# A change to a kernel

A Trainium2 kernel in raw Bass. Each change is traced through the code before it is run; then its result is given, and at the end why.

## The inputs

The reference program's inputs, by name, type and shape:

~~~text
x: float32 [128, 32, 512]
itok_B_0_23: int32 [128]
itok_B_0_7: int32 [128]
L0_cond_W: float32 [512, 512]
L0_cond_b: float32 [512]
L0_cond_lora_As: float32 [32, 512, 16]
L0_cond_lora_Bs: float32 [32, 16, 512]
L0_ffn_W_gate: float32 [1376, 512]
L0_ffn_W_up: float32 [1376, 512]
L0_ffn_W_down: float32 [512, 1376]
L1_cond_W: float32 [512, 512]
L1_cond_Wr: float32 [8, 512]
L1_cond_A: float32 [8, 16, 512]
L1_cond_B: float32 [8, 512, 16]
L1_ffn_W_base: float32 [512, 512]
L1_ffn_b_base: float32 [512]
L1_ffn_W_router: float32 [8, 512]
L1_ffn_A: float32 [8, 16, 512]
L1_ffn_B: float32 [8, 512, 16]
~~~

## The kernel

This version passes the check below.

~~~python
from contextlib import ExitStack
import concourse.bass as bass
from concourse import mybir
F32 = mybir.dt.float32
F32R = mybir.dt.float32r
I32 = mybir.dt.int32
ALU = mybir.AluOpType
ACT = mybir.ActivationFunctionType
AXX = mybir.AxisListType.X
P = 128
TOK = 512
LANG_BIAS = 5.0
SCALING = 2.0
DMA_INC = 16
class Count:
    def __init__(self, sem, step=1):
        self.sem, self.step, self.value = sem, step, 0
    def next(self):
        self.value += self.step
        return (self.sem, self.value)
    def mark(self):
        return (self.sem, self.value)
class Queue:
    def __init__(self):
        self.items = []
    def wait(self, *marks):
        for sem, value in marks:
            self.items.append(lambda e, sem=sem, value=value: e.wait_ge(sem, value))
    def do(self, emit, count=None):
        if count is None:
            self.items.append(emit)
            return None
        mark = count.next()
        self.items.append(lambda e: emit(e).then_inc(count.sem, count.step))
        return mark
    def replay(self, engine):
        for item in self.items:
            item(engine)
def build(nc, x, slots, langs, w0, b0, ab_table, w_gate, w_up, w_down, wb1, rhs2, ra1, b2t, b1, out):
    n_tiles, KC, _, _ = x.shape
    D = KC * P
    DFF = w_gate.shape[2]
    FCH = [min(P, DFF - j) for j in range(0, DFF, P)]
    NF = len(FCH)
    n_batch = slots.shape[0] * slots.shape[1]
    SEQ = n_tiles * TOK // n_batch
    R = 16
    GB = P // R
    GT = GB * SEQ
    NG = TOK // GT
    E = P // R
    LH = E + E * R
    TC = TOK // P
    n_lang_cols = n_tiles * TC
    at = [(nc.sbuf_base + 31) // 32 * 32]
    def region(nbytes):
        start = at[0]
        at[0] += (nbytes + 31) // 32 * 32
        return start
    def sb(name, shape, dt, offset):
        return nc.alloc_sbuf_tensor_at(name, [P] + list(shape), dt, offset=offset)
    W = 4
    GU = [4 * KC * f * W for f in FCH]
    gu_region = region(sum(GU))
    work_region = region(57344)
    act_region = region(2 * 2 * KC * TOK * W)
    raw_region = region(2 * KC * TOK * W)
    res_region = region(KC * TOK * W)
    stage_region = region(2 * TOK * W)
    const_region = at[0]
    act_hi = [sb(f"act_hi{s}", [KC, TOK], F32R, act_region + s * 2 * KC * TOK * W) for s in range(2)]
    act_lo = [sb(f"act_lo{s}", [KC, TOK], F32R, act_region + (2 * s + 1) * KC * TOK * W) for s in range(2)]
    raw = [sb(f"raw{s}", [KC, TOK], F32, raw_region + s * KC * TOK * W) for s in range(2)]
    res = [sb(f"res{m}", [TOK], F32, res_region + m * TOK * W) for m in range(KC)]
    stage = [sb(f"stage{s}", [TOK], F32, stage_region + s * TOK * W) for s in range(2)]
    gu_at = [gu_region + sum(GU[:j]) for j in range(NF)]
    gu_w = [sb(f"gate_up{j}", [4, KC, FCH[j]], F32R, gu_at[j]) for j in range(NF)]
    o = [work_region]
    def work(name, shape, dt):
        n = W
        for s in shape:
            n *= s
        h = sb(name, shape, dt, o[0])
        o[0] += (n + 31) // 32 * 32
        return h
    ab = [work(f"ab{g}", [2 * D], F32) for g in range(NG)]
    a_hi = work("a_hi", [NG, KC, P], F32R)
    a_lo = work("a_lo", [NG, KC, P], F32R)
    w0_hi = work("w0_hi", [KC, D], F32R)
    w0_lo = work("w0_lo", [KC, D], F32R)
    b_hi = [work(f"b_hi{s}", [NG, D], F32R) for s in range(2)]
    b_lo = [work(f"b_lo{s}", [NG, D], F32R) for s in range(2)]
    lh_hi = [work(f"lh_hi{s}", [TOK], F32R) for s in range(2)]
    lh_lo = [work(f"lh_lo{s}", [TOK], F32R) for s in range(2)]
    assert o[0] <= work_region + 57344
    w0_raw = sb("w0_raw", [KC, D], F32, res_region)
    c_out = [sb(f"c_out{s}", [TOK], F32, res_region + s * TOK * W) for s in range(2)]
    h_masked = sb("h_masked", [TOK], F32, res_region + 2 * TOK * W)
    o[0] = work_region
    s_buf = [work(f"s_buf{s}", [TOK], F32) for s in range(2)]
    h_hi = [work(f"h_hi{s}", [TOK], F32R) for s in range(2)]
    h_lo = [work(f"h_lo{s}", [TOK], F32R) for s in range(2)]
    down_at = o[0]
    down_hi = [work(f"down_hi{j}", [D], F32R) for j in range(NF)]
    down_lo = [work(f"down_lo{j}", [D], F32R) for j in range(NF)]
    assert o[0] <= work_region + 57344
    o[0] = gu_region
    wb1_sb = work("wb1", [KC, D + E * R], F32)
    rhs2_sb = work("rhs2", [KC, D + LH], F32)
    ra1_sb = work("ra1", [KC, LH], F32)
    b2_raw = work("b2_raw", [D], F32)
    m2_hi = work("m2_hi", [KC + 1, D], F32R)
    m2_lo = work("m2_lo", [KC + 1, D], F32R)
    ra2 = work("ra2", [KC + 1, LH], F32)
    b2_hi = work("b2_hi", [D], F32R)
    b2_lo = work("b2_lo", [D], F32R)
    GU_FREE = 7
    assert o[0] <= gu_at[GU_FREE]
    o[0] = gu_at[GU_FREE]
    lh = [work(f"lh{i}", [TC, LH], F32) for i in range(2)]
    hg = [work(f"hg{i}", [TC, E, R], F32) for i in range(2)]
    hg1t = work("hg1t", [TOK], F32)
    hg1_hi = [work(f"hg1_hi{s}", [TOK], F32R) for s in range(2)]
    hg1_lo = [work(f"hg1_lo{s}", [TOK], F32R) for s in range(2)]
    logit = work("logit", [TC, E], F32)
    top = work("top", [TC], F32)
    diff = work("diff", [TC, E], F32)
    expo = work("expo", [TC, E], F32)
    z_sum = work("z_sum", [TC], F32)
    z_inv = work("z_inv", [TC], F32)
    prob = work("prob", [TC, E], F32)
    greater = work("greater", [TC, E, E], F32)
    equal = work("equal", [TC, E, E], F32)
    rank = work("rank", [TC, E], F32)
    picked = work("picked", [TC, E], F32)
    p_sum = work("p_sum", [TC], F32)
    p_inv = work("p_inv", [TC], F32)
    gate = work("gate", [TC, E], F32)
    assert o[0] <= gu_region + sum(GU)
    o[0] = down_at
    raw.append(work("raw2", [KC, TOK], F32))
    hg2_hi = work("hg2_hi", [TOK], F32R)
    hg2_lo = work("hg2_lo", [TOK], F32R)
    o[0] = const_region
    ident = work("ident", [P], F32)
    own_batch = work("own_batch", [GT], F32)
    before = work("before", [E, E], F32)
    expert_i = work("expert_i", [E], I32)
    expert_f = work("expert_f", [E], F32)
    b0_sb = work("b0", [KC], F32)
    b1_sb = work("b1", [KC], F32)
    part_i = work("part_i", [1], I32)
    r_i = work("r_i", [1], I32)
    r_f = work("r_f", [1], F32)
    slot_i = work("slot_i", [n_batch // GB], I32)
    row_i = work("row_i", [n_batch // GB], I32)
    lang_i = work("lang_i", [n_lang_cols], I32)
    lang_f = work("lang_f", [n_lang_cols], F32)
    lang_hot = work("lang_hot", [n_lang_cols, E], F32)
    acc = [nc.alloc_psum_tensor(f"acc{m}", [P, TOK], F32) for m in range(KC)]
    ring = [nc.alloc_psum_tensor(f"ring{i}", [P, TOK], F32) for i in range(4)]
    c_dram = nc.dram_tensor("c_scratch", list(x.shape), F32, kind="Internal").ap()
    x2_dram = nc.dram_tensor("x2_scratch", list(x.shape), F32, kind="Internal").ap()
    def count(name, step=1):
        return Count(nc.alloc_semaphore(name), step)
    def dma_count(name):
        return count(name, DMA_INC)
    raw_in = [[dma_count(f"raw_in{s}_{k}") for k in range(KC)] for s in range(3)]
    res_in = [dma_count(f"res_in{m}") for m in range(KC)]
    res_out = [dma_count(f"res_out{m}") for m in range(KC)]
    w0_in = [dma_count(f"w0_in{k}") for k in range(KC)]
    stage_in = [dma_count(f"stage_in{s}") for s in range(2)]
    ab_in = [dma_count(f"ab_in{g}") for g in range(NG)]
    c_stored = [dma_count(f"c_stored{s}") for s in range(2)]
    slots_in = dma_count("slots_in")
    small_in = dma_count("small_in")
    late_in = [dma_count(f"late_in{i}") for i in range(4)]
    pe_acc = count("pe_acc")
    pe_ring = count("pe_ring")
    pe_down = count("pe_down")
    act_split = count("act_split")
    act_acc = count("act_acc")
    act_ring = count("act_ring")
    act_h = count("act_h")
    act_exp = count("act_exp")
    dve_split = count("dve_split")
    dve_acc = count("dve_acc")
    dve_ring = count("dve_ring")
    dve_h = count("dve_h")
    dve_chain = count("dve_chain")
    pool_const = count("pool_const")
    pool_w = count("pool_w")
    pe, act, dve, pool, sp = Queue(), Queue(), Queue(), Queue(), Queue()
    acc_free = [None] * KC
    ring_free = [None] * 4
    turn = [0]
    def take_ring():
        b = turn[0] % 4
        turn[0] += 1
        if ring_free[b] is not None:
            pe.wait(ring_free[b])
        return b
    def take_acc(m):
        if acc_free[m] is not None:
            pe.wait(acc_free[m])
    def mm(out_ap, lhs, rhs, start, stop, cnt=None):
        return pe.do(lambda e: e.matmul(out_ap, lhs, rhs, start=start, stop=stop, skip_group_check=True), cnt)
    def mm3(out_ap, w_hi, w_lo, v_hi, v_lo, start, stop, cnt=None):
        mm(out_ap, w_hi, v_hi, start, False)
        mm(out_ap, w_hi, v_lo, False, False)
        return mm(out_ap, w_lo, v_hi, False, stop, cnt)
    def copy(q, out_ap, in_ap, cnt=None):
        return q.do(lambda e: e.activation(out_ap, in_ap, ACT.Copy), cnt)
    def tt(q, out_ap, a, b, op, cnt=None):
        return q.do(lambda e: e.tensor_tensor(out_ap, a, b, op), cnt)
    def dma(q, dst, src, cnt):
        return q.do(lambda e: e.dma_start(dst, src), cnt)
    def plain(ap):
        return ap.bitcast(F32)
    raw_free = [[], [], []]
    unit_done = {}
    loaded, halves = {}, {}
    def raw_slot(u):
        return u % 2 if u < 2 * n_tiles else (u - 2 * n_tiles) % 3
    c_store_mark, x2_store_mark = {}, {}
    def load_unit(u, k_only=None):
        s = raw_slot(u)
        phase, t = divmod(u, n_tiles)
        src = (x, c_dram, x2_dram)[phase]
        if k_only in (None, 0):
            sp.wait(*raw_free[s])
            if phase == 1:
                sp.wait(*c_store_mark[t])
            if phase == 2:
                sp.wait(*x2_store_mark[t])
            loaded[u] = [None] * KC
        for k in (range(KC) if k_only is None else [k_only]):
            loaded[u][k] = dma(sp, raw[s][:, k, :], src[t, k], raw_in[s][k])
    def split_unit(u, ks=None):
        s, h = raw_slot(u), u % 2
        for k in (range(KC) if ks is None else ks):
            act.wait(loaded[u][k])
            if k == 0 and u >= 2:
                act.wait(unit_done[u - 2])
            hi = copy(act, act_hi[h][:, k, :], raw[s][:, k, :], act_split)
            dve.wait(hi)
            lo = tt(dve, act_lo[h][:, k, :], raw[s][:, k, :], plain(act_hi[h][:, k, :]), ALU.subtract, dve_split)
            halves.setdefault(u, [None] * KC)[k] = lo
        if u < 2 * n_tiles:
            raw_free[s] = [halves[u][KC - 1]] if halves[u][KC - 1] else []
    pool.do(lambda e: e.iota(part_i[:, :], [[0, 1]], base=0, channel_multiplier=1), pool_const)
    part_ready = pool_const.mark()
    pool.do(lambda e: e.memset(ident[:, :], 0.0), pool_const)
    pool.wait(pool_const.mark())
    ident_ready = pool.do(lambda e: e.affine_select(
        out=ident[:, :], in_=ident[:, :], compare_op=ALU.not_equal, fill=1.0, base=0,
        pattern=[[-1, P]], channel_multiplier=1), pool_const)
    slot_rows = slots.unsqueeze(1).to_broadcast([GB, R, n_batch // GB])
    dma(pool, slot_i[:, :], slot_rows, slots_in)
    dve.wait(part_ready)
    dve.do(lambda e: e.tensor_single_scalar(r_i[:, :], part_i[:, :], R - 1, ALU.bitwise_and), dve_chain)
    dve.wait(dve_chain.mark())
    dve.do(lambda e: e.tensor_copy(r_f[:, :], r_i[:, :]), dve_chain)
    dve.wait(dve_chain.mark())
    dve.wait(slots_in.mark())
    rows_ready = dve.do(lambda e: e.tensor_scalar(row_i[:, :], slot_i[:, :], float(R), r_f[:, 0:1],
                                                  ALU.mult, ALU.add), dve_chain)
    ab_free = [[] for _ in range(NG)]
    ab_ready = {}
    def gather(t):
        for g in range(NG):
            pool.wait(*ab_free[g])
            if t == 0:
                pool.wait(rows_ready)
            col = NG * t + g
            ab_ready[t, g] = pool.do(lambda e, g=g, col=col: e.indirect_dma_start(
                out=ab[g][:, :], out_offset=None, in_=ab_table,
                in_offset=bass.IndirectOffsetOnAxis(ap=row_i[:, col:col + 1], axis=0)), ab_in[g])
    a_ready, b_ready, lh_ready = {}, {}, {}
    def turn_a(t):
        s = t % 2
        for g in range(NG):
            pe.wait(ab_ready[t, g])
            if t == 0:
                pe.wait(ident_ready)
            b = take_ring()
            for k in range(KC):
                done = pe.do(lambda e, b=b, g=g, k=k: e.transpose(
                    ring[b][:, k * P:(k + 1) * P], ab[g][:, k * P:(k + 1) * P], ident[:, :]),
                    pe_ring if k == KC - 1 else None)
            act.wait(done)
            hi = copy(act, a_hi[:, g, :, :], ring[b][:, :].rearrange("p (k c) -> p k c", k=KC), act_split)
            dve.wait(hi)
            a_ready[t, g] = tt(dve, a_lo[:, g, :, :], ring[b][:, :].rearrange("p (k c) -> p k c", k=KC),
                               plain(a_hi[:, g, :, :]), ALU.subtract, dve_split)
            ring_free[b] = a_ready[t, g]
            hi = copy(act, b_hi[s][:, g, :], ab[g][:, D:2 * D], act_split)
            dve.wait(hi)
            b_ready[t, g] = tt(dve, b_lo[s][:, g, :], ab[g][:, D:2 * D], plain(b_hi[s][:, g, :]),
                               ALU.subtract, dve_split)
            ab_free[g] = [done, b_ready[t, g]]
    def lora_in(t):
        u, s = t, t % 2
        b = take_ring()
        for g in range(NG):
            pe.wait(a_ready[t, g])
            for k in range(KC):
                if g == 0:
                    pe.wait(halves[u][k])
                tok = slice(g * GT, (g + 1) * GT)
                done = mm3(ring[b][:, tok], a_hi[:, g, k, :], a_lo[:, g, k, :],
                           act_hi[u % 2][:, k, tok], act_lo[u % 2][:, k, tok], k == 0, k == KC - 1,
                           pe_ring if (g, k) == (NG - 1, KC - 1) else None)
        dve.wait(done)
        if t == 0:
            dve.wait(mask_ready)
        masked = dve.do(lambda e: e.scalar_tensor_tensor(
            out=h_masked[:, :].rearrange("p (g c) -> p g c", g=NG),
            in0=ring[b][:, :].rearrange("p (g c) -> p g c", g=NG), scalar=SCALING,
            in1=own_batch[:, :].unsqueeze(1).to_broadcast([P, NG, GT]), op0=ALU.mult, op1=ALU.mult), dve_ring)
        ring_free[b] = masked
        act.wait(masked)
        hi = copy(act, lh_hi[s][:, :], h_masked[:, :], act_split)
        dve.wait(hi)
        lh_ready[t] = tt(dve, lh_lo[s][:, :], h_masked[:, :], plain(lh_hi[s][:, :]), ALU.subtract, dve_split)
    def cond_base(t, m, k):
        mm3(acc[m][:, :], w0_hi[:, k, m * P:(m + 1) * P], w0_lo[:, k, m * P:(m + 1) * P],
            act_hi[t % 2][:, k, :], act_lo[t % 2][:, k, :], k == 0, False)
    c_slot_mark = [None, None]
    def cond_lora(t, m):
        s = t % 2
        for g in range(NG):
            tok = slice(g * GT, (g + 1) * GT)
            done = mm3(acc[m][:, tok], b_hi[s][:, g, m * P:(m + 1) * P], b_lo[s][:, g, m * P:(m + 1) * P],
                       lh_hi[s][:, tok], lh_lo[s][:, tok], False, g == NG - 1,
                       pe_acc if g == NG - 1 else None)
        o_slot = m % 2
        act.wait(done)
        if c_slot_mark[o_slot] is not None:
            act.wait(c_slot_mark[o_slot])
        acc_free[m] = act.do(lambda e: e.activation(c_out[o_slot][:, :], acc[m][:, :], ACT.Identity,
                                                    bias=b0_sb[:, m:m + 1]), act_acc)
        sp.wait(acc_free[m])
        c_slot_mark[o_slot] = dma(sp, c_dram[t, m], c_out[o_slot][:, :], c_stored[o_slot])
        c_store_mark.setdefault(t, [None, None])[o_slot] = c_slot_mark[o_slot]
        return done
    stage_free = [None, None]
    stage_turn = [0]
    gu_ready, down_ready = {}, {}
    def stage_weights(pieces):
        for kind, j in pieces:
            s = stage_turn[0] % 2
            stage_turn[0] += 1
            f = FCH[j]
            if stage_free[s] is not None:
                sp.wait(stage_free[s])
            if kind == "down":
                landed = dma(sp, stage[s][0:f, :], w_down[j * P:j * P + f, :], stage_in[s])
                view, hi, lo = stage[s][0:f, :], down_hi[j][0:f, :], down_lo[j][0:f, :]
            else:
                i = 0 if kind == "gate" else 2
                view = stage[s][:, 0:KC * f].rearrange("p (k c) -> p k c", k=KC)
                landed = dma(sp, view, (w_gate if kind == "gate" else w_up)[:, :, j * P:j * P + f], stage_in[s])
                hi, lo = gu_w[j][:, i, :, :], gu_w[j][:, i + 1, :, :]
            pool.wait(landed)
            if kind == "down" and j == 0:
                pool.wait(phase_c_done)
            first = pool.do(lambda e, hi=hi, view=view: e.tensor_copy(hi, view), pool_w)
            pool.wait(first)
            second = tt(pool, lo, view, plain(hi), ALU.subtract, pool_w)
            stage_free[s] = second
            (down_ready if kind == "down" else gu_ready)[j] = second
    gu_pieces = [(kind, j) for j in range(NF) for kind in ("gate", "up")]
    for k in range(KC):
        load_unit(0, k)
        dma(sp, w0_raw[:, k, :], w0[:, k, :], w0_in[k])
    gather(0)
    pool.do(lambda e: e.memset(own_batch[:, :], 1.0), pool_const)
    mask_view = own_batch[:, :].rearrange("p (b t) -> p b t", b=GB)
    pool.wait(pool_const.mark())
    pool.do(lambda e: e.affine_select(out=mask_view, in_=mask_view, compare_op=ALU.is_ge, fill=0.0, base=0,
                                      pattern=[[-R, GB], [0, SEQ]], channel_multiplier=1), pool_const)
    pool.wait(pool_const.mark())
    mask_ready = pool.do(lambda e: e.affine_select(
        out=mask_view, in_=mask_view, compare_op=ALU.is_ge, fill=0.0, base=R - 1,
        pattern=[[R, GB], [0, SEQ]], channel_multiplier=-1), pool_const)
    pool.do(lambda e: e.memset(before[:, :, :], 1.0), pool_const)
    pool.wait(pool_const.mark())
    before_ready = pool.do(lambda e: e.affine_select(
        out=before[:, :, :], in_=before[:, :, :], compare_op=ALU.is_gt, fill=0.0, base=0,
        pattern=[[1, E], [-1, E]], channel_multiplier=0), pool_const)
    expert_ready = pool.do(lambda e: e.iota(expert_i[:, :], [[1, E]], base=0, channel_multiplier=0), pool_const)
    for k in range(KC):
        split_unit(0, [k])
        act.wait(w0_in[k].mark())
        hi = copy(act, w0_hi[:, k, :], w0_raw[:, k, :], act_split)
        dve.wait(hi)
        w0_ready = tt(dve, w0_lo[:, k, :], w0_raw[:, k, :], plain(w0_hi[:, k, :]), ALU.subtract, dve_split)
        pe.wait(halves[0][k], w0_ready)
        if k == KC - 1:
            turn_a(0)
        for m in range(KC):
            cond_base(0, m, k)
    dma(pool, b0_sb[:, :], b0, small_in)
    dma(pool, b1_sb[:, :], b1, small_in)
    lang_rows = langs.unsqueeze(1).to_broadcast([P // SEQ, SEQ, n_lang_cols])
    dma(pool, lang_i[:, :], lang_rows, small_in)
    small_ready = small_in.mark()
    act.wait(small_ready)
    load_unit(1)
    lora_in(0)
    gather(1)
    turn_a(1)
    gather(2)
    for t in range(n_tiles):
        nxt = t + 1
        split_unit(nxt)
        if t + 2 <= n_tiles:
            load_unit(t + 2)
        for m in range(KC):
            take_acc(m)
            if t == 0:
                if m == 0:
                    pe.wait(lh_ready[0], b_ready[0, 0], b_ready[0, 1])
            else:
                for k in range(KC):
                    cond_base(t, m, k)
                if m == 0:
                    pe.wait(lh_ready[t], b_ready[t, 0], b_ready[t, 1])
            done = cond_lora(t, m)
            if m == 0 and 0 < t < n_tiles - 1:
                turn_a(nxt)
                if t + 2 < n_tiles:
                    gather(t + 2)
            if m < KC - 1:
                stage_weights(gu_pieces[3 * t + m:3 * t + m + 1])
            if m == 1 and nxt < n_tiles:
                lora_in(nxt)
        unit_done[t] = done
    phase_c_done = done
    dve.wait(small_ready, expert_ready, before_ready)
    dve.do(lambda e: e.tensor_copy(lang_f[:, :], lang_i[:, :]), dve_chain)
    dve.do(lambda e: e.tensor_copy(expert_f[:, :], expert_i[:, :]), dve_chain)
    dve.wait(dve_chain.mark())
    tt(dve, lang_hot[:, :, :], lang_f[:, :].unsqueeze(2).to_broadcast([P, n_lang_cols, E]),
       expert_f[:, :].unsqueeze(1).to_broadcast([P, n_lang_cols, E]), ALU.is_equal, dve_chain)
    U2 = 2 * n_tiles
    lh_free, hg_free = [None, None], [None, None]
    hg_ready = [{}, {}]
    hgt_ready = [{}, {}]
    s1_done = {}
    def chain(emit):
        dve.wait(dve_chain.mark())
        return dve.do(emit, dve_chain)
    def router(i, t, banks, done):
        for half in range(2):
            act.wait(done[half])
            if half == 0 and lh_free[i] is not None:
                act.wait(lh_free[i])
            got = copy(act, lh[i][:, 2 * half:2 * half + 2, :],
                       ring[banks[half]][:, 0:2 * LH].rearrange("p (c n) -> p c n", c=2), act_ring)
            ring_free[banks[half]] = got
        dve.wait(got)
        def over(ap):
            return ap[:, :].unsqueeze(2).to_broadcast([P, TC, E])
        if i == 0:
            chain(lambda e: e.scalar_tensor_tensor(
                out=logit[:, :, :], in0=lang_hot[:, TC * t:TC * t + TC, :], scalar=LANG_BIAS,
                in1=lh[i][:, :, 0:E], op0=ALU.mult, op1=ALU.add))
            logits = logit[:, :, :]
        else:
            logits = lh[i][:, :, 0:E]
        chain(lambda e: e.tensor_reduce(top[:, :], logits, AXX, ALU.max))
        d = chain(lambda e: e.tensor_tensor(diff[:, :, :], logits, over(top), ALU.subtract))
        act.wait(d)
        ex = act.do(lambda e: e.activation(expo[:, :, :], diff[:, :, :], ACT.Exp), act_exp)
        if i == 0:
            keys, weight = logits, expo[:, :, :]
        else:
            dve.wait(ex)
            chain(lambda e: e.tensor_reduce(z_sum[:, :], expo[:, :, :], AXX, ALU.add))
            chain(lambda e: e.reciprocal(z_inv[:, :], z_sum[:, :]))
            chain(lambda e: e.tensor_tensor(prob[:, :, :], expo[:, :, :], over(z_inv), ALU.mult))
            keys, weight = prob[:, :, :], prob[:, :, :]
        other = keys.unsqueeze(2).to_broadcast([P, TC, E, E])
        own = keys.unsqueeze(3).to_broadcast([P, TC, E, E])
        chain(lambda e: e.tensor_tensor(greater[:, :, :, :], other, own, ALU.is_gt))
        dve.do(lambda e: e.tensor_tensor(equal[:, :, :, :], other, own, ALU.is_equal), dve_chain)
        chain(lambda e: e.tensor_tensor(equal[:, :, :, :], equal[:, :, :, :],
                                        before[:, :, :].unsqueeze(1).to_broadcast([P, TC, E, E]), ALU.mult))
        chain(lambda e: e.tensor_tensor(greater[:, :, :, :], greater[:, :, :, :], equal[:, :, :, :], ALU.add))
        chain(lambda e: e.tensor_reduce(rank[:, :, :], greater[:, :, :, :], AXX, ALU.add))
        dve.wait(ex)
        chain(lambda e: e.scalar_tensor_tensor(out=picked[:, :, :], in0=rank[:, :, :], scalar=1.5,
                                               in1=weight, op0=ALU.is_lt, op1=ALU.mult))
        chain(lambda e: e.tensor_reduce(p_sum[:, :], picked[:, :, :], AXX, ALU.add))
        chain(lambda e: e.reciprocal(p_inv[:, :], p_sum[:, :]))
        chain(lambda e: e.scalar_tensor_tensor(out=gate[:, :, :], in0=picked[:, :, :], scalar=SCALING,
                                               in1=over(p_inv), op0=ALU.mult, op1=ALU.mult))
        if hg_free[i] is not None:
            dve.wait(hg_free[i])
        hg_ready[i][t] = chain(lambda e: e.tensor_tensor(
            hg[i][:, :, :, :], lh[i][:, :, E:LH].rearrange("p c (e r) -> p c e r", e=E),
            gate[:, :, :].unsqueeze(3).to_broadcast([P, TC, E, R]), ALU.mult))
        lh_free[i] = hg_ready[i][t]
    def route(i, t):
        u = U2 + t
        s = raw_slot(u)
        if i == 0:
            pe.wait(*loaded[u])
            if t == 0:
                pe.wait(late_ready["ra1"])
            table = ra1_sb
        else:
            pe.wait(hgt_f32_ready[t])
            table = ra2
        banks, done = [], []
        for half in range(2):
            b = take_ring()
            banks.append(b)
            for c2 in range(2):
                c = 2 * half + c2
                tok = slice(c * P, (c + 1) * P)
                cols = ring[b][:, c2 * LH:(c2 + 1) * LH]
                for k in range(KC):
                    last = k == KC - 1 and i == 0
                    ready = mm(cols, raw[s][:, k, tok], table[:, k, :], k == 0, last,
                               pe_ring if last and c2 == 1 else None)
                if i == 1:
                    ready = mm(cols, hg1t[:, tok], table[:, KC, :], False, True,
                               pe_ring if c2 == 1 else None)
            done.append(ready)
        router(i, t, banks, done)
    hgt_f32_ready = {}
    def turn_h(i, t):
        b = take_ring()
        pe.wait(hg_ready[i][t])
        flat = hg[i][:, :, :, :].rearrange("p c e r -> p c (e r)")
        for c in range(TC):
            done = pe.do(lambda e, c=c: e.transpose(ring[b][:, c * P:(c + 1) * P], flat[:, c, :], ident[:, :]),
                         pe_ring if c == TC - 1 else None)
        hg_free[i] = done
        hi_t, lo_t = (hg1_hi[t % 2], hg1_lo[t % 2]) if i == 0 else (hg2_hi, hg2_lo)
        act.wait(done)
        if i == 0:
            hgt_f32_ready[t] = copy(act, hg1t[:, :], ring[b][:, :], act_ring)
        hi = copy(act, hi_t[:, :], ring[b][:, :], act_split)
        dve.wait(hi)
        hgt_ready[i][t] = tt(dve, lo_t[:, :], ring[b][:, :], plain(hi_t[:, :]), ALU.subtract, dve_split)
        ring_free[b] = hgt_ready[i][t]
    def out_base(t, m):
        u = U2 + t
        take_acc(m)
        if m == 0:
            pe.wait(*halves[u])
            pe.wait(hgt_ready[0][t])
        cols = slice(m * P, (m + 1) * P)
        for k in range(KC):
            mm3(acc[m][:, :], m2_hi[:, k, cols], m2_lo[:, k, cols],
                act_hi[u % 2][:, k, :], act_lo[u % 2][:, k, :], k == 0, False)
        mm3(acc[m][:, :], m2_hi[:, KC, cols], m2_lo[:, KC, cols],
            hg1_hi[t % 2][:, :], hg1_lo[t % 2][:, :], False, False)
    out_stored = {}
    def out_close(t, m):
        u = U2 + t
        s = raw_slot(u)
        if m == 0:
            pe.wait(hgt_ready[1][t])
        cols = slice(m * P, (m + 1) * P)
        done = mm3(acc[m][:, :], b2_hi[:, cols], b2_lo[:, cols], hg2_hi[:, :], hg2_lo[:, :],
                   False, True, pe_acc)
        dve.wait(done)
        dve.wait(res_out[m].mark())
        acc_free[m] = dve.do(lambda e: e.scalar_tensor_tensor(
            out=res[m][:, :], in0=acc[m][:, :], scalar=b1_sb[:, m:m + 1], in1=raw[s][:, m, :],
            op0=ALU.add, op1=ALU.add), dve_acc)
        sp.wait(acc_free[m])
        dma(sp, out[t, m], res[m][:, :], res_out[m])
        if m == KC - 1:
            unit_done[u] = done
            raw_free[s] = [acc_free[m], done]
    late_ready = {}
    def load_late():
        sp.wait(gu_last[GU_FREE - 1])
        late_ready["ra1"] = dma(sp, ra1_sb[:, :, :], ra1, late_in[0])
        late_ready["wb1"] = dma(sp, wb1_sb[:, :, :], wb1, late_in[1])
        late_ready["rhs2"] = dma(sp, rhs2_sb[:, :, :], rhs2, late_in[2])
        late_ready["b2"] = dma(sp, b2_raw[:, :], b2t, late_in[3])
        pool.wait(late_ready["b2"])
        hi = pool.do(lambda e: e.tensor_copy(b2_hi[:, :], b2_raw[:, :]), pool_w)
        pool.wait(hi)
        late_ready["b2_split"] = tt(pool, b2_lo[:, :], b2_raw[:, :], plain(b2_hi[:, :]), ALU.subtract, pool_w)
    def weight_products(i):
        if i == 0:
            pe.wait(late_ready["wb1"], late_ready["rhs2"])
        ba, bb = take_ring(), take_ring()
        rows = slice(i * P, (i + 1) * P)
        for k in range(KC):
            wide = mm(ring[ba][:, :], wb1_sb[:, k, rows], rhs2_sb[:, k, 0:D], k == 0, k == KC - 1,
                      pe_ring if k == KC - 1 else None)
        for k in range(KC):
            slim = mm(ring[bb][:, 0:LH], wb1_sb[:, k, rows], rhs2_sb[:, k, D:D + LH], k == 0, k == KC - 1,
                      pe_ring if k == KC - 1 else None)
        act.wait(wide)
        hi = copy(act, m2_hi[:, i, :], ring[ba][:, :], act_split)
        dve.wait(hi)
        ring_free[ba] = tt(dve, m2_lo[:, i, :], ring[ba][:, :], plain(m2_hi[:, i, :]), ALU.subtract, dve_split)
        act.wait(slim)
        ring_free[bb] = copy(act, ra2[:, i, :], ring[bb][:, 0:LH], act_ring)
        return [ring_free[ba], ring_free[bb]]
    s_free, h_free = [None, None], [None, None]
    h_ready = {}
    gu_last = {}
    def gate_up(t, j):
        u, f, s = n_tiles + t, FCH[j], j % 2
        if t == 0:
            pe.wait(gu_ready[j])
        if j == 0:
            pe.wait(*halves[u])
        marks = []
        for i, cnt in ((0, pe_ring), (2, pe_ring)):
            b = take_ring()
            for k in range(KC):
                done = mm3(ring[b][0:f, :], gu_w[j][:, i, k, :], gu_w[j][:, i + 1, k, :],
                           act_hi[u % 2][:, k, :], act_lo[u % 2][:, k, :], k == 0, k == KC - 1,
                           cnt if k == KC - 1 else None)
            marks.append((b, done))
        (bg, gate_done), (bu, up_done) = marks
        gu_last[j] = up_done
        if j == NF - 1:
            unit_done[u] = up_done
        act.wait(gate_done)
        if s_free[s] is not None:
            act.wait(s_free[s])
        silu = act.do(lambda e: e.activation(s_buf[s][0:f, :], ring[bg][0:f, :], ACT.Silu), act_ring)
        ring_free[bg] = silu
        dve.wait(silu, up_done)
        prod = tt(dve, s_buf[s][0:f, :], s_buf[s][0:f, :], ring[bu][0:f, :], ALU.mult, dve_ring)
        ring_free[bu] = prod
        act.wait(prod)
        if h_free[s] is not None:
            act.wait(h_free[s])
        hi = copy(act, h_hi[s][0:f, :], s_buf[s][0:f, :], act_h)
        dve.wait(hi, prod)
        h_ready[j] = tt(dve, h_lo[s][0:f, :], s_buf[s][0:f, :], plain(h_hi[s][0:f, :]), ALU.subtract, dve_h)
        s_free[s] = h_ready[j]
    def down(t, j):
        f, s = FCH[j], j % 2
        pe.wait(h_ready[j])
        if t == 0:
            pe.wait(down_ready[j])
        for m in range(KC):
            if j == 0:
                take_acc(m)
            cols = slice(m * P, (m + 1) * P)
            last = j == NF - 1
            done = mm3(acc[m][:, :], down_hi[j][0:f, cols], down_lo[j][0:f, cols],
                       h_hi[s][0:f, :], h_lo[s][0:f, :], j == 0, last,
                       pe_acc if last else (pe_down if m == KC - 1 else None))
            if last:
                close_tile(t, m, done)
        h_free[s] = done
    res_loaded = {}
    def load_residual(t):
        for m in range(KC):
            if t == 0:
                sp.wait(acc_free[m])
                sp.wait(c_stored[0].mark(), c_stored[1].mark(), lh_ready[n_tiles - 1])
            sp.wait(res_out[m].mark())
            res_loaded[m] = dma(sp, res[m][:, :], x[t, m], res_in[m])
    def close_tile(t, m, done):
        dve.wait(done, res_loaded[m])
        acc_free[m] = tt(dve, res[m][:, :], acc[m][:, :], res[m][:, :], ALU.add, dve_acc)
        sp.wait(acc_free[m])
        stored = dma(sp, x2_dram[t, m], res[m][:, :], res_out[m])
        x2_store_mark.setdefault(t, []).append(stored)
    for t in range(n_tiles):
        u = n_tiles + t
        last_tile = t == n_tiles - 1
        load_unit(u + 1)
        load_residual(t)
        for j in range(NF):
            gate_up(t, j)
            if t == 0:
                stage_weights([("down", j)])
            if 2 <= j < 2 + KC:
                split_unit(u + 1, [j - 2])
            if last_tile and j == GU_FREE - 1:
                load_late()
            if last_tile and j == NF - 1:
                load_unit(U2 + 1)
            if j > 0:
                down(t, j - 1)
            if last_tile and j == NF - 1:
                route(0, 0)
        down(t, NF - 1)
    phase_f_done = pe_acc.mark()
    raw_free[2] = [phase_f_done]
    for i in range(KC + 1):
        folded = weight_products(i)
    split_unit(U2 + 1)
    load_unit(U2 + 2)
    turn_h(0, 0)
    pe.wait(*folded)
    route(1, 0)
    route(0, 1)
    pe.wait(late_ready["b2_split"])
    out_base(0, 0)
    out_base(0, 1)
    turn_h(1, 0)
    turn_h(0, 1)
    out_base(0, 2)
    route(1, 1)
    out_base(0, 3)
    for m in range(KC):
        out_close(0, m)
    route(0, 2)
    load_unit(U2 + 3)
    turn_h(1, 1)
    for t in range(1, n_tiles):
        if t + 1 < n_tiles:
            split_unit(U2 + t + 1)
        for m in range(KC):
            out_base(t, m)
            out_close(t, m)
            if m == 0 and t + 1 < n_tiles:
                turn_h(0, t + 1)
            if m == 1 and t + 1 < n_tiles:
                route(1, t + 1)
            if m == 2 and t + 2 < n_tiles:
                route(0, t + 2)
        if t + 3 < n_tiles:
            load_unit(U2 + t + 3)
        if t + 1 < n_tiles:
            turn_h(1, t + 1)
    sp.wait(*[r.mark() for r in res_out], *[c.mark() for c in c_stored])
    with nc.Block() as block:
        @block.sync
        def _(e):
            sp.replay(e)
        @block.gpsimd
        def _(e):
            pool.replay(e)
        @block.scalar
        def _(e):
            act.replay(e)
        @block.vector
        def _(e):
            dve.replay(e)
        @block.tensor
        def _(e):
            pe.replay(e)
def kernel(x, itok_B_0_23, itok_B_0_7, L0_cond_W, L0_cond_b, L0_cond_lora_As, L0_cond_lora_Bs,
           L0_ffn_W_gate, L0_ffn_W_up, L0_ffn_W_down, L1_cond_W, L1_cond_Wr, L1_cond_A, L1_cond_B,
           L1_ffn_W_base, L1_ffn_b_base, L1_ffn_W_router, L1_ffn_A, L1_ffn_B):
    import numpy as np
    import concourse.bacc as bacc
    from concourse.bass_utils import run_bass_kernel_spmd
    def chunked(w):
        w = np.asarray(w)
        return w.reshape(-1, P, w.shape[1]).transpose(1, 0, 2)
    x = np.asarray(x)
    B, S, D = x.shape
    n_tiles = B * S // TOK
    A0, B0 = np.asarray(L0_cond_lora_As), np.asarray(L0_cond_lora_Bs)
    A1, B1 = np.asarray(L1_cond_A), np.asarray(L1_cond_B)
    A2, B2 = np.asarray(L1_ffn_A), np.asarray(L1_ffn_B)
    arrays = {
        "x": x.reshape(n_tiles, TOK, D // P, P).transpose(0, 2, 3, 1),
        "slots": np.asarray(itok_B_0_23).reshape(-1, P // 16).T,
        "langs": np.asarray(itok_B_0_7).reshape(-1, P // S).T,
        "w0": chunked(np.asarray(L0_cond_W).T),
        "b0": np.asarray(L0_cond_b).reshape(-1, P).T,
        "ab_table": np.concatenate([A0.transpose(0, 2, 1), B0], axis=2).reshape(-1, 2 * D),
        "w_gate": chunked(np.asarray(L0_ffn_W_gate).T),
        "w_up": chunked(np.asarray(L0_ffn_W_up).T),
        "w_down": np.asarray(L0_ffn_W_down).T,
        "wb1": chunked(np.concatenate([np.asarray(L1_cond_W), B1.transpose(1, 0, 2).reshape(D, -1)], axis=1)),
        "rhs2": chunked(np.concatenate([np.asarray(L1_ffn_W_base).T, np.asarray(L1_ffn_W_router).T,
                                        A2.reshape(-1, D).T], axis=1)),
        "ra1": chunked(np.concatenate([np.asarray(L1_cond_Wr), A1.reshape(-1, D)], axis=0).T),
        "b2t": B2.transpose(0, 2, 1).reshape(-1, D),
        "b1": np.asarray(L1_ffn_b_base).reshape(-1, P).T,
    }
    arrays = {k: np.ascontiguousarray(v) for k, v in arrays.items()}
    nc = bacc.Bacc("TRN2", target_bir_lowering=False, num_devices=1)
    args = {k: nc.dram_tensor(f"in_{k}", v.shape, mybir.dt.from_np(v.dtype), kind="ExternalInput").ap()
            for k, v in arrays.items()}
    out = nc.dram_tensor("out", (n_tiles, D // P, P, TOK), F32, kind="ExternalOutput").ap()
    build(nc, out=out, **args)
    result = run_bass_kernel_spmd(nc, [{f"in_{k}": v for k, v in arrays.items()}], core_ids=[0])
    y = result.results[0]["out"]
    return y.transpose(0, 3, 1, 2).reshape(B, S, D)
~~~

## The check

Each version is built for the chip and then run in the instruction-level simulator with its race detector on. The run must end, and the outputs must be finite and agree with the reference within bounds. A version can fail by a data race, a semaphore race, a deadlock, NaN or inf, wrong values, a read of memory that it has not written, or a refusal by the build. The simulator fills memory that was never written with NaN and refuses most reads of bytes that still belong to an earlier tile.

## Change 1, to the kernel above

~~~diff
--- before.py
+++ after.py
@@ -111,13 +111,14 @@
     b2_raw = work("b2_raw", [D], F32)
     m2_hi = work("m2_hi", [KC + 1, D], F32R)
     m2_lo = work("m2_lo", [KC + 1, D], F32R)
-    ra2 = work("ra2", [KC + 1, LH], F32)
+    xt_hi = work("xt_hi", [KC, 2 * LH], F32R)
+    xt_lo = work("xt_lo", [KC, 2 * LH], F32R)
+    ra2 = work("ra2", [LH], F32)
     b2_hi = work("b2_hi", [D], F32R)
     b2_lo = work("b2_lo", [D], F32R)
-    GU_FREE = 7
+    GU_FREE = 8
     assert o[0] <= gu_at[GU_FREE]
-    o[0] = gu_at[GU_FREE]
-    lh = [work(f"lh{i}", [TC, LH], F32) for i in range(2)]
+    lx = [work(f"lx{s}", [TC, 2 * LH], F32) for s in range(2)]
     hg = [work(f"hg{i}", [TC, E, R], F32) for i in range(2)]
     hg1t = work("hg1t", [TOK], F32)
     hg1_hi = [work(f"hg1_hi{s}", [TOK], F32R) for s in range(2)]
@@ -139,6 +140,8 @@
     assert o[0] <= gu_region + sum(GU)
     o[0] = down_at
     raw.append(work("raw2", [KC, TOK], F32))
+    act_hi.append(work("act_hi2", [KC, TOK], F32R))
+    act_lo.append(work("act_lo2", [KC, TOK], F32R))
     hg2_hi = work("hg2_hi", [TOK], F32R)
     hg2_lo = work("hg2_lo", [TOK], F32R)
     o[0] = const_region
@@ -220,11 +223,13 @@
     raw_free = [[], [], []]
     unit_done = {}
     loaded, halves = {}, {}
-    def raw_slot(u):
+    def slot(u):
         return u % 2 if u < 2 * n_tiles else (u - 2 * n_tiles) % 3
+    def slot_before(u):
+        return u - 2 if u < 2 * n_tiles + 2 else (u - 3 if u > 2 * n_tiles + 2 else None)
     c_store_mark, x2_store_mark = {}, {}
     def load_unit(u, k_only=None):
-        s = raw_slot(u)
+        s = slot(u)
         phase, t = divmod(u, n_tiles)
         src = (x, c_dram, x2_dram)[phase]
         if k_only in (None, 0):
@@ -237,11 +242,12 @@
         for k in (range(KC) if k_only is None else [k_only]):
             loaded[u][k] = dma(sp, raw[s][:, k, :], src[t, k], raw_in[s][k])
     def split_unit(u, ks=None):
-        s, h = raw_slot(u), u % 2
+        s = h = slot(u)
         for k in (range(KC) if ks is None else ks):
             act.wait(loaded[u][k])
             if k == 0 and u >= 2:
-                act.wait(unit_done[u - 2])
+                before_u = slot_before(u)
+                act.wait(phase_f_done if before_u is None else unit_done[before_u])
             hi = copy(act, act_hi[h][:, k, :], raw[s][:, k, :], act_split)
             dve.wait(hi)
             lo = tt(dve, act_lo[h][:, k, :], raw[s][:, k, :], plain(act_hi[h][:, k, :]), ALU.subtract, dve_split)
@@ -309,7 +315,7 @@
                     pe.wait(halves[u][k])
                 tok = slice(g * GT, (g + 1) * GT)
                 done = mm3(ring[b][:, tok], a_hi[:, g, k, :], a_lo[:, g, k, :],
-                           act_hi[u % 2][:, k, tok], act_lo[u % 2][:, k, tok], k == 0, k == KC - 1,
+                           act_hi[slot(u)][:, k, tok], act_lo[slot(u)][:, k, tok], k == 0, k == KC - 1,
                            pe_ring if (g, k) == (NG - 1, KC - 1) else None)
         dve.wait(done)
         if t == 0:
@@ -445,31 +451,25 @@
     tt(dve, lang_hot[:, :, :], lang_f[:, :].unsqueeze(2).to_broadcast([P, n_lang_cols, E]),
        expert_f[:, :].unsqueeze(1).to_broadcast([P, n_lang_cols, E]), ALU.is_equal, dve_chain)
     U2 = 2 * n_tiles
-    lh_free, hg_free = [None, None], [None, None]
+    lx_ready, hg_free = {}, [None, None]
     hg_ready = [{}, {}]
     hgt_ready = [{}, {}]
-    s1_done = {}
     def chain(emit):
         dve.wait(dve_chain.mark())
         return dve.do(emit, dve_chain)
-    def router(i, t, banks, done):
-        for half in range(2):
-            act.wait(done[half])
-            if half == 0 and lh_free[i] is not None:
-                act.wait(lh_free[i])
-            got = copy(act, lh[i][:, 2 * half:2 * half + 2, :],
-                       ring[banks[half]][:, 0:2 * LH].rearrange("p (c n) -> p c n", c=2), act_ring)
-            ring_free[banks[half]] = got
-        dve.wait(got)
+    def router(i, t):
+        both = lx[t % 2]
+        mine = both[:, :, i * LH:(i + 1) * LH]
+        dve.wait(lx_ready[i, t])
         def over(ap):
             return ap[:, :].unsqueeze(2).to_broadcast([P, TC, E])
         if i == 0:
             chain(lambda e: e.scalar_tensor_tensor(
                 out=logit[:, :, :], in0=lang_hot[:, TC * t:TC * t + TC, :], scalar=LANG_BIAS,
-                in1=lh[i][:, :, 0:E], op0=ALU.mult, op1=ALU.add))
+                in1=mine[:, :, 0:E], op0=ALU.mult, op1=ALU.add))
             logits = logit[:, :, :]
         else:
-            logits = lh[i][:, :, 0:E]
+            logits = mine[:, :, 0:E]
         chain(lambda e: e.tensor_reduce(top[:, :], logits, AXX, ALU.max))
         d = chain(lambda e: e.tensor_tensor(diff[:, :, :], logits, over(top), ALU.subtract))
         act.wait(d)
@@ -500,37 +500,41 @@
         if hg_free[i] is not None:
             dve.wait(hg_free[i])
         hg_ready[i][t] = chain(lambda e: e.tensor_tensor(
-            hg[i][:, :, :, :], lh[i][:, :, E:LH].rearrange("p c (e r) -> p c e r", e=E),
+            hg[i][:, :, :, :], mine[:, :, E:LH].rearrange("p c (e r) -> p c e r", e=E),
             gate[:, :, :].unsqueeze(3).to_broadcast([P, TC, E, R]), ALU.mult))
-        lh_free[i] = hg_ready[i][t]
-    def route(i, t):
+    def route_x(t):
         u = U2 + t
-        s = raw_slot(u)
-        if i == 0:
-            pe.wait(*loaded[u])
-            if t == 0:
-                pe.wait(late_ready["ra1"])
-            table = ra1_sb
-        else:
-            pe.wait(hgt_f32_ready[t])
-            table = ra2
-        banks, done = [], []
+        v = slot(u)
+        pe.wait(*halves[u])
+        if t == 0:
+            pe.wait(late_ready["ra1_split"], *folded)
+        for c in range(TC):
+            b = take_ring()
+            tok = slice(c * P, (c + 1) * P)
+            for k in range(KC):
+                done = mm3(ring[b][:, 0:2 * LH], act_hi[v][:, k, tok], act_lo[v][:, k, tok],
+                           xt_hi[:, k, :], xt_lo[:, k, :], k == 0, k == KC - 1,
+                           pe_ring if k == KC - 1 else None)
+            act.wait(done)
+            if c == 0 and t >= 2:
+                act.wait(hg_ready[1][t - 2])
+            ring_free[b] = copy(act, lx[t % 2][:, c, :], ring[b][:, 0:2 * LH], act_ring)
+        lx_ready[0, t] = ring_free[b]
+        router(0, t)
+    def route_h(t):
+        pe.wait(hgt_f32_ready[t])
         for half in range(2):
             b = take_ring()
-            banks.append(b)
             for c2 in range(2):
                 c = 2 * half + c2
-                tok = slice(c * P, (c + 1) * P)
-                cols = ring[b][:, c2 * LH:(c2 + 1) * LH]
-                for k in range(KC):
-                    last = k == KC - 1 and i == 0
-                    ready = mm(cols, raw[s][:, k, tok], table[:, k, :], k == 0, last,
-                               pe_ring if last and c2 == 1 else None)
-                if i == 1:
-                    ready = mm(cols, hg1t[:, tok], table[:, KC, :], False, True,
-                               pe_ring if c2 == 1 else None)
-            done.append(ready)
-        router(i, t, banks, done)
+                done = mm(ring[b][:, c2 * LH:(c2 + 1) * LH], hg1t[:, c * P:(c + 1) * P], ra2[:, :],
+                          True, True, pe_ring if c2 == 1 else None)
+            part = lx[t % 2][:, 2 * half:2 * half + 2, LH:2 * LH]
+            dve.wait(done)
+            ring_free[b] = tt(dve, part, part, ring[b][:, 0:2 * LH].rearrange("p (c n) -> p c n", c=2),
+                              ALU.add, dve_ring)
+        lx_ready[1, t] = ring_free[b]
+        router(1, t)
     hgt_f32_ready = {}
     def turn_h(i, t):
         b = take_ring()
@@ -557,13 +561,13 @@
         cols = slice(m * P, (m + 1) * P)
         for k in range(KC):
             mm3(acc[m][:, :], m2_hi[:, k, cols], m2_lo[:, k, cols],
-                act_hi[u % 2][:, k, :], act_lo[u % 2][:, k, :], k == 0, False)
+                act_hi[slot(u)][:, k, :], act_lo[slot(u)][:, k, :], k == 0, False)
         mm3(acc[m][:, :], m2_hi[:, KC, cols], m2_lo[:, KC, cols],
             hg1_hi[t % 2][:, :], hg1_lo[t % 2][:, :], False, False)
     out_stored = {}
     def out_close(t, m):
         u = U2 + t
-        s = raw_slot(u)
+        s = slot(u)
         if m == 0:
             pe.wait(hgt_ready[1][t])
         cols = slice(m * P, (m + 1) * P)
@@ -579,13 +583,18 @@
         if m == KC - 1:
             unit_done[u] = done
             raw_free[s] = [acc_free[m], done]
-    late_ready = {}
+    late_ready, folded = {}, []
     def load_late():
         sp.wait(gu_last[GU_FREE - 1])
         late_ready["ra1"] = dma(sp, ra1_sb[:, :, :], ra1, late_in[0])
         late_ready["wb1"] = dma(sp, wb1_sb[:, :, :], wb1, late_in[1])
         late_ready["rhs2"] = dma(sp, rhs2_sb[:, :, :], rhs2, late_in[2])
         late_ready["b2"] = dma(sp, b2_raw[:, :], b2t, late_in[3])
+        pool.wait(late_ready["ra1"])
+        hi = pool.do(lambda e: e.tensor_copy(xt_hi[:, :, 0:LH], ra1_sb[:, :, :]), pool_w)
+        pool.wait(hi)
+        late_ready["ra1_split"] = tt(pool, xt_lo[:, :, 0:LH], ra1_sb[:, :, :], plain(xt_hi[:, :, 0:LH]),
+                                     ALU.subtract, pool_w)
         pool.wait(late_ready["b2"])
         hi = pool.do(lambda e: e.tensor_copy(b2_hi[:, :], b2_raw[:, :]), pool_w)
         pool.wait(hi)
@@ -606,8 +615,14 @@
         dve.wait(hi)
         ring_free[ba] = tt(dve, m2_lo[:, i, :], ring[ba][:, :], plain(m2_hi[:, i, :]), ALU.subtract, dve_split)
         act.wait(slim)
-        ring_free[bb] = copy(act, ra2[:, i, :], ring[bb][:, 0:LH], act_ring)
-        return [ring_free[ba], ring_free[bb]]
+        if i < KC:
+            hi = copy(act, xt_hi[:, i, LH:2 * LH], ring[bb][:, 0:LH], act_split)
+            dve.wait(hi)
+            ring_free[bb] = tt(dve, xt_lo[:, i, LH:2 * LH], ring[bb][:, 0:LH], plain(xt_hi[:, i, LH:2 * LH]),
+                               ALU.subtract, dve_split)
+        else:
+            ring_free[bb] = copy(act, ra2[:, :], ring[bb][:, 0:LH], act_ring)
+        folded[:] = [ring_free[ba], ring_free[bb]]
     s_free, h_free = [None, None], [None, None]
     h_ready = {}
     gu_last = {}
@@ -622,7 +637,7 @@
             b = take_ring()
             for k in range(KC):
                 done = mm3(ring[b][0:f, :], gu_w[j][:, i, k, :], gu_w[j][:, i + 1, k, :],
-                           act_hi[u % 2][:, k, :], act_lo[u % 2][:, k, :], k == 0, k == KC - 1,
+                           act_hi[slot(u)][:, k, :], act_lo[slot(u)][:, k, :], k == 0, k == KC - 1,
                            cnt if k == KC - 1 else None)
             marks.append((b, done))
         (bg, gate_done), (bu, up_done) = marks
@@ -674,61 +689,62 @@
         sp.wait(acc_free[m])
         stored = dma(sp, x2_dram[t, m], res[m][:, :], res_out[m])
         x2_store_mark.setdefault(t, []).append(stored)
+    stage_weights([("down", 0), ("down", 1)])
     for t in range(n_tiles):
         u = n_tiles + t
         last_tile = t == n_tiles - 1
         load_unit(u + 1)
         load_residual(t)
         for j in range(NF):
+            if last_tile and j == NF - 1:
+                for i in range(KC + 1):
+                    weight_products(i)
             gate_up(t, j)
-            if t == 0:
-                stage_weights([("down", j)])
+            if t == 0 and j + 2 < NF:
+                stage_weights([("down", j + 2)])
             if 2 <= j < 2 + KC:
                 split_unit(u + 1, [j - 2])
             if last_tile and j == GU_FREE - 1:
+                load_unit(U2 + 1)
                 load_late()
-            if last_tile and j == NF - 1:
-                load_unit(U2 + 1)
             if j > 0:
                 down(t, j - 1)
             if last_tile and j == NF - 1:
-                route(0, 0)
+                split_unit(U2 + 1)
+                route_x(0)
         down(t, NF - 1)
     phase_f_done = pe_acc.mark()
     raw_free[2] = [phase_f_done]
-    for i in range(KC + 1):
-        folded = weight_products(i)
-    split_unit(U2 + 1)
     load_unit(U2 + 2)
+    route_x(1)
     turn_h(0, 0)
-    pe.wait(*folded)
-    route(1, 0)
-    route(0, 1)
     pe.wait(late_ready["b2_split"])
     out_base(0, 0)
+    route_h(0)
+    turn_h(0, 1)
     out_base(0, 1)
+    out_base(0, 2)
     turn_h(1, 0)
-    turn_h(0, 1)
-    out_base(0, 2)
-    route(1, 1)
+    route_h(1)
+    split_unit(U2 + 2)
     out_base(0, 3)
     for m in range(KC):
         out_close(0, m)
-    route(0, 2)
     load_unit(U2 + 3)
+    route_x(2)
     turn_h(1, 1)
     for t in range(1, n_tiles):
-        if t + 1 < n_tiles:
-            split_unit(U2 + t + 1)
         for m in range(KC):
             out_base(t, m)
             out_close(t, m)
             if m == 0 and t + 1 < n_tiles:
                 turn_h(0, t + 1)
             if m == 1 and t + 1 < n_tiles:
-                route(1, t + 1)
+                route_h(t + 1)
+                if t + 2 < n_tiles:
+                    split_unit(U2 + t + 2)
             if m == 2 and t + 2 < n_tiles:
-                route(0, t + 2)
+                route_x(t + 2)
         if t + 3 < n_tiles:
             load_unit(U2 + t + 3)
         if t + 1 < n_tiles:
~~~

### Trace

1. Hunks in order.
 - Buffers: `xt_hi`/`xt_lo` are added, `ra2` shrinks to `[LH]`, `GU_FREE` goes from 7 to 8, and the restart `o[0] = gu_at[GU_FREE]` goes. `lx[t%2]` replaces `lh[i]`; `hg` stays `hg{i}`.
 - A third `act_hi`/`act_lo` is placed after `raw2`.
 - `slot`/`slot_before` replace `raw_slot`/`u % 2`, and `split_unit` waits change.
 - `router` reads `lx`; `route` becomes `route_x` and `route_h`.
 - `load_late` splits `ra1` on the Pool queue; `weight_products` splits into `xt`; `folded` becomes a mutated list.
 - Down staging runs two pieces ahead. `weight_products` moves before the last `gate_up`. The phase 2 prologue and loop are reordered.

2. Sizes. `out_base` uses m up to 3, so KC=4 and D=512. `b_ready[0, 1]` gives NG=2, with E=8, LH=136, TC=4. With NF=11 the down layout takes 12288 + 22·2048 = 57344, which just meets its assert. Late region: 10240+10368+2176+2048+10240+10240+4352+4352+544+2048+2048 = 58656, and `gu_at[8]` = 65536, so the assert holds. `lx` then starts at 58656, inside chunk 7, and the scratch ends near 84800. With a last chunk of 96 columns, the region is 88064. The regions keep their sizes, so the total does not grow.

3. Are those bytes free when written? `load_late` has `sp.wait(gu_last[GU_FREE - 1])`, the up matmul of chunk 7 in the last tile, so DMA and Pool writes up to 58656 come after chunks 0 to 7 are read. `lx` and the router scratch cover chunks 7 to 10. Their first writer is the copy in `route_x(0)`, which waits on a matmul issued after `gate_up(last, 10)`. The PSUM page of the Trainium skill says matmuls start and complete in program order, so this closes.

4. `weight_products` before `gate_up(7, 10)`. It writes `m2`, `xt` and `ra2`, bytes 24832 to 54560, in chunks 3 to 6, while chunk 10 lies above 81920. The PE waits for `late_ready["wb1"]` and `late_ready["rhs2"]`, issued on the sync queue at j=7 behind `load_unit(U2 + 1)`. That load needs `raw_free[1]` (the split of unit 15) and the store of x2 tile 1, both older. No cycle forms.

5. Who writes `xt` before `route_x(0)`? Columns 0:LH come from the Pool queue, closed by `late_ready["ra1_split"]`. Columns LH:2LH come from i=0..3, and `folded` ends with the marks of i=4: a later `dve_split` value, and an `act_ring` value for `ra2`. ScalarE and VectorE queues are FIFO and the counts are cumulative, so the earlier pieces are covered.

6. Split slots. Slots in phases 0 and 1 match `u % 2`. `split_unit(U2 + 1)` waits for `unit_done[U2 - 1]`, set in `gate_up(7, 10)` just before. `split_unit(U2 + 2)` takes `phase_f_done`, assigned before that call. `act_hi2` and `act_lo2` overlie `down_hi[4..10]` and `down_lo[0]`, all read before that mark. For U2+3, `slot_before` gives U2 and `unit_done[U2]` is set in `out_close(0, 3)`, after `route_x(0)` on the PE. These hold.

7. Early down staging. Pool order puts `pool.wait(phase_c_done)` ahead of `down_hi[0]`, hence ahead of chunk 1 too. The stage slots were freed by gate/up pieces whose Pool work needs nothing from phase 1. This closes.

8. `lx` reuse. `route_x(2)` writes `lx[0]` after `act.wait(hg_ready[1][t - 2])`, i.e. `hg_ready[1][0]`, set by `route_h(0)` earlier in the code. `route_h` adds one PSUM tensor to an SBUF tensor on VectorE, which is legal, and `router` waits on `lx_ready[1, t]`. A 272-column fp32 output is 1088 bytes, inside one bank.

9. Is `hg[i]` still protected? There is one buffer per i, not per tile. The guard in `router` is `if hg_free[i] is not None: dve.wait(hg_free[i])`, and `hg_free[i] = done` is set only in `turn_h`. The prologue now runs `route_x(0)` in the last tile, then `route_x(1)`, then `turn_h(0, 0)`.
 - `route_x(0)` calls `router(0, 0)`: `hg_free[0]` is None, DVE writes `hg[0]` for tile 0, and `hg_ready[0][0]` is set.
 - `route_x(1)` calls `router(0, 1)`: `hg_free[0]` is still None, so no wait is emitted, and DVE writes `hg[0]` again for tile 1.
 - `turn_h(0, 0)` then has the PE wait for `hg_ready[0][0]` and transpose `hg[0]`.

10. Does another wait order that second write against the transposes? The write follows `dve.wait(lx_ready[0, t])`, which rests on copies that wait for the `route_x(1)` matmuls, all issued before the transposes. The rest are `dve_chain` and `act_exp` waits; none names a `turn_h(0, 0)` increment. On the other side, the PE waits for the tile 0 value of `dve_chain` only, which does not exclude the tile 1 write. The PE read and the DVE write of `hg[0]` are unordered. In the old order `turn_h(0, 0)` came before `route(0, 1)`, so `hg_free[0]` existed.

11. Remaining uses. `router(0, 2)` comes after `turn_h(0, 1)`, and in the loop `turn_h(0, t+1)` at m=0 precedes `route_x(t+2)` at m=2. `hg[1]`: `turn_h(1, 0)` precedes `route_h(1)`. `hg1t`: `route_h(0)` precedes `turn_h(0, 1)` on the PE. `hg2` is rewritten only after `out_close` of the previous tile. These close.

12. Weighing. The missing order in step 9 is in the emitted queues on every schedule. The transposes would usually read before the long router chain reaches its last write, so values could even come out right, but nothing enforces it, and no deadlock or build refusal was found ahead of it. The forecast is that the race detector reports a write-after-read race on `hg0` between VectorE's `router(0, 1)` and TensorE's `turn_h(0, 0)`.

Verdict before the run: it fails with a data race (chance of passing: 4 in 100).

### Result

The version failed with a data race.

~~~text
RaceCondition: Single-core race (core 0)
WRITE(hg0_131) without proper synchronization with prior op READ(hg0_131) which is PE instruction #4137, but this WRITE is only synchronized with PE instructions through #4136.
Prior Instruction I-8273 :  PE Matmult wait:S[dve_chain]>=19 out=[dt.float32@ring2_set:[[512, 128], [1, 128]]] in=[dt.float32@ident_157_set:[[128, 128], [1, 128]], dt.float32@hg0_131_set:[[512, 128], [1, 128]]] start_tensor_calc=True stop_tensor_calc=True is_transpose=True tile_size=(128, 128) tile_position=(0, 0) 
Current Instruction I-2966 : DVE TensorTensor wait:S[dve_chain]>=31 out=[dt.float32@hg0_131_set:[[512, 128], [1, 512]]] in=[dt.float32@lx1_130_set+8:[[1088, 128], [272, 4], [1, 128]], dt.float32@gate_151_set:[[32, 128], [1, 32], [0, 16]]] op=AluOpType.mult  update:S[dve_chain]++1
~~~

## Trying a fix

Step 9 found it: I-2966 is `router(0, 1)` writing `hg[0]`, covered only through PE #4136; I-8273, PE #4137, is a `turn_h(0, 0)` transpose. The repair must set `hg_free[0]` before that router, keeping the `route_x(1)` matmuls early and adding no buffer.

~~~diff
--- before.py
+++ after.py
@@ -521,4 +521,6 @@
             ring_free[b] = copy(act, lx[t % 2][:, c, :], ring[b][:, 0:2 * LH], act_ring)
         lx_ready[0, t] = ring_free[b]
+        if t == 1:
+            turn_h(0, 0)
         router(0, t)
     def route_h(t):
@@ -718,5 +720,4 @@
     load_unit(U2 + 2)
     route_x(1)
-    turn_h(0, 0)
     pe.wait(late_ready["b2_split"])
     out_base(0, 0)
~~~

`router(0, 1)` now finds `hg_free[0]` set, so VectorE waits for the last transpose before rewriting `hg0`. The TensorE order is unchanged. The moved VectorE subtraction needs only the tile 0 router and copies queued earlier, so no cycle appears. Space does not change. The remaining risk is a second fault hidden by the first, or routing values that shift under the split products; neither was found by hand. Chance of passing: 88 in 100.

The patched version passed the check.

The pass confirms that `hg_free[0]` now exists before `router(0, 1)`; the patched version was not run on a chip. It cures the fault. The moved subtraction needs more than the tile 0 router and copies: it also waits for its own transposes, which follow the `route_x(1)` matmuls on TensorE. All of tile 1's router now queues behind it on VectorE. Calling `turn_h(0, 0)` before `route_x(1)` would also order the write.

## Why change 1 failed

The rule comes from the code: a reuse mark tested with `is not None` must exist when the next write is traced, or no wait is emitted. In the first kernel `turn_h(0, 0)` preceded `route(0, 1)`, so it did. The Trainium skill's architecture page calls unsynchronised access by independent engines a real hazard.

On a chip a late PE could transpose tile 1's values.

The trace in hindsight. Steps 9 and 10 decided it: the None guard, then the search for any other ordering, with the buffer and both engines named. The `dve_chain` counts in the message agree with the code. The byte sums recount to 58656, 65536 and 84800. The values NF=11 and eight tiles, one or both used in steps 2, 3, 4 and 6, are inferred rather than printed; the row stride of `lx1` in the message equals 4·272 and supports LH=136 and TC=4. The patched version keeps the layout, slots and early staging, so its pass supports the closings of steps 2 to 8. Step 12's remark that values could still come out right was not tested.

To carry over. When a reorder of traced calls moves a second write of a single buffer ahead of the read, check that the reuse mark tested with `is not None` has been assigned by then; otherwise the wait silently disappears.
